# A change to a kernel

A Trainium2 kernel in raw Bass. Each change is traced through the code before it is run; then its result is given, and at the end why.

## The inputs

From the reference program:

~~~python
kernel_name = 'mk_flamingo_gated_d1_seqx_r2_81eb84'
~~~

The reference program's inputs, by name, type and shape:

~~~text
x: float32 [8, 512, 512]
ctx_1024: float32 [8, 512, 512]
g_xattn: float32 [1]
g_ffn: float32 [1]
L0_xattn_Wq_c: float32 [512, 512]
L0_xattn_bq_c: float32 [512]
L0_xattn_Wk_s: float32 [512, 512]
L0_xattn_bk_s: float32 [512]
L0_xattn_Wv_s: float32 [512, 512]
L0_xattn_bv_s: float32 [512]
L0_xattn_Wq_s: float32 [512, 512]
L0_xattn_bq_s: float32 [512]
L0_xattn_Wk_c: float32 [512, 512]
L0_xattn_bk_c: float32 [512]
L0_xattn_Wv_c: float32 [512, 512]
L0_xattn_bv_c: float32 [512]
L0_xattn_Wg: float32 [512, 1024]
L0_xattn_bg: float32 [512]
L0_ffn_router_w: float32 [512, 8]
L0_ffn_router_b: float32 [8]
L0_ffn_expert_w: float32 [8, 512, 512]
L0_ffn_expert_b: float32 [8, 512]
~~~

## The kernel

This version passes the check below. Parts that the changes do not touch are left out, as marked.

~~~python
from contextlib import ExitStack
import concourse.bass as bass
from concourse import mybir
from concourse.alu_op_type import AluOpType as ALU
F32 = mybir.dt.float32
F32R = mybir.dt.float32r
BF16 = mybir.dt.bfloat16
I32 = mybir.dt.int32
ACT = mybir.ActivationFunctionType
AX = mybir.AxisListType.X
P = 128
B, L, H, E = 8, 512, 512, 8
C = H // P
T = L // P
N = B * L
SCALE = float(H) ** -0.5
EPS = 1e-5
HI, LO = 0, 1
PASSES = ((HI, HI), (HI, LO), (LO, HI))
TILES = (N + E * (P - 1)) // P
SLOTS = E * N + TILES * P
EARLY = 20
ROWS, NORMED, PAIR, BIAS, BANK, OUT = 6, 3, 3, 7, 4, 4
LOADS = 4
SP_LOADS = 4
FIRST_LATE = 14
FILLS = 5
LINE = 16
ROWX = H + LINE
PARTS = 3
WG_S, A_X, A_C, CT, XT, WV_S, WV_C, WG_C, PAIRS = range(9)
LATE = (WG_C, WV_S, WV_C, WG_S)
# ... lines 33 to 35 left out
    def __init__(self, sync, scalar, vector, gpsimd, tensor):
        self.sync, self.scalar, self.vector, self.gpsimd, self.tensor = sync, scalar, vector, gpsimd, tensor
def f32(ap):
    return ap.bitcast(F32)
def gated_attention_and_experts(nc, x, ctx_in, g_xattn, g_ffn, Wq_c, bq_c, Wk_s, bk_s, Wv_s, bv_s,
# ... lines 41 to 45 left out
    x1_dram = nc.dram_tensor("x1_rows", (N + 1, ROWX), F32, kind="Internal").ap()
    x1_early = nc.dram_tensor("x1_rows_early", (N - L, ROWX), F32, kind="Internal").ap()
    list_dram = nc.dram_tensor("token_lists", (SLOTS, LINE), I32, kind="Internal").ap()
    with ExitStack() as top:
        def sb(name, shape, dt=F32):
            return top.enter_context(nc.sbuf_tensor(name, shape, dt))
        k = Shared()
        with ExitStack() as scope:
            k.slot_as_f32 = [scope.enter_context(nc.sbuf_tensor(f"slot{i}_as_f32", [P, 2, C, H], F32)) for i in range(9)]
# ... lines 55 to 60 left out
        k.c_col = sb("c_col", [P, 2, C])
        k.bv_col = sb("bv_col", [P, 2, C])
        k.bg_half = sb("bg_half", [P, C])
        k.tanh_g = sb("tanh_g", [P, 2])
        k.router_parts = sb("router_parts", [P, C, PARTS, E], BF16)
# ... lines 66 to 77 left out
        with nc.sbuf_tensor("pairs_as_f32", [P, 2, 2 * C * L], F32) as pairs_as_f32:
            k.pairs_as_f32 = pairs_as_f32
        k.mm_bank, k.tr_bank, k.u_bank = (
            [top.enter_context(nc.psum_tensor(f"{name}{i}", [P, 512], F32)) for i in range(n)]
# ... lines 82 to 84 left out
                                        bq_s=bq_s, Wk_c=Wk_c, bk_c=bk_c, bv_c=bv_c, bg=bg, g_xattn=g_xattn,
                                        g_ffn=g_ffn, router_w=router_w, router_b=router_b))
        with ExitStack() as scope:
            attention = attention_part(nc, scope, top, k, x_rows, c_rows, x1_dram, x1_early, list_dram, expert_w,
                                       (Wg[:, 0:H], Wv_s, Wv_c, Wg[:, H:2 * H]), weights)
        experts = experts_part(nc, top, k, x1_dram, x1_early, list_dram, out_rows, expert_b, attention)
        with nc.Block(no_gpsimd_drain=True) as block:
            @block.sync
            def _(sp):
                attention.sync(sp, weights.sync(sp), experts.sync(sp))
            @block.scalar
            def _(act):
                attention.scalar(act, weights.scalar(act), experts.scalar(act))
            @block.vector
            def _(dve):
                attention.vector(dve, weights.vector(dve), experts.vector(dve))
            @block.gpsimd
            def _(pool):
                attention.gpsimd(pool, weights.gpsimd(pool), experts.gpsimd(pool))
            @block.tensor
            def _(pe):
                attention.tensor(pe, weights.tensor(pe), experts.tensor(pe))
def product(pe, bank, lhsT, rhs, start=True, stop=True, before=lambda c: None):
    n = 0
    for c in range(C):
        before(c)
        for a, b in PASSES:
            last = pe.matmul(bank, lhsT(a, c), rhs(b, c), start=start and n == 0,
                             stop=stop and n == C * len(PASSES) - 1)
            n += 1
    return last
def await_count(engine, carrier, semaphore, count):
    engine.wait_ge(semaphore, count)
    engine.sem_inc(carrier, 1)
SCALED = 3
WARM = 24
WEIGHTS_STEPS = ("WARM", "B", "W", "ACC", "SC", "AC", "A", "AE", "FOLD", "SM")
def opening_steps():
    names = """WARM0 W00 AC00 W01 XS0 AC01 W02 XS1 W03 B0 XN0 XN1 XS2 XS3 AC02 XT0 XT1 XN2 XN3 ACC00 AC03
               AE00 ACC01 AE01 XT2 XT3 AE02 ACC02 AE03 ACC03 W10 SC00 SC01"""
    return [step_of(name) for name in names.split()]
def step_of(name):
    kind = name.rstrip("0123456789")
    digits = [int(x) for x in name[len(kind):]]
    return kind, 0, digits[0] if len(digits) == 2 else 0, digits[-1]
def weights_part(nc, top, k, x1_dram, list_dram, w):
    arena, ident, desk = k.arena, k.ident, k.slot_as_f32[A_C]
    bank, b_bank, row_bank = k.u_bank, k.mm_bank[0], k.mm_bank[0]
    def sem(name):
        return top.enter_context(nc.semaphore(name))
    place = [0]
    def on_desk(n, rows=P):
        place[0] += n
        return desk[0:rows, HI].rearrange("p c h -> p (c h)")[:, place[0] - n:place[0]]
    folded = [[desk[:, LO, 2 * d + i] for i in range(2)] for d in range(2)]
    b_rows, b_cols, ones = on_desk(P, 7 * C), on_desk(4 * C), on_desk(P)
    b_product, b_const = on_desk(2 * C), on_desk(2)
    g_raw, zeros = on_desk(2), on_desk(ROWX // LINE, LINE)
    in_parts = on_desk(3 * C * E).rearrange("p (n c e) -> p n c e", n=3, c=C)
    router_sb, router_rest = in_parts[:, 0], in_parts[:, 1:3]
    rank_i, tile_i, list_i = (on_desk(n).bitcast(I32) for n in (E, TILES, E))
    scaled = [on_desk(H) for _ in range(SCALED)]
    fill_i = k.slot_as_f32[WG_S][:, HI].rearrange("p c h -> p (c h)")[:, 0:SLOTS // P // FILLS * LINE].bitcast(I32)
    raw = [[k.slot_as_f32[WG_C][:, 0], k.slot_as_f32[WG_C][:, 1]],
           [k.slot_as_f32[CT][:, HI], k.slot_as_f32[CT][:, LO]]]
    pair = [[arena[:, WG_S], arena[:, PAIRS]], [arena[:, WV_S], arena[:, WV_C]]]
    raw_loaded, raw_loaded_2 = [sem(f"raw_loaded{c}") for c in range(C)], sem("raw_loaded_of_2")
    b_loaded, small_loaded, filled, drams_filled = sem("b_loaded"), sem("small_loaded"), sem("filled"), sem("drams_filled")
    consts, scalars_ready = sem("consts"), sem("scalars_ready")
    pool_chain, dve_links = sem("w_pool_chain"), sem("w_dve_chain")
    b_tr, b_ready = sem("b_transposed"), sem("b_ready")
    nat_hi, nat_lo = sem("nat_hi"), sem("nat_lo")
    scaled_up, folded_up, folded_col = sem("scaled_up"), sem("folded_up"), sem("folded_col")
    router_split = sem("router_split")
    group_mm, group_hi, group_lo = sem("w_group_mm"), sem("w_group_hi"), sem("w_group_lo")
    fold_mm, fold_read = sem("fold_mm"), sem("fold_read")
    VECTORS = ("bk_s", "bq_c", "bk_c", "bq_s", "bv_s", "bv_c", "bg")
    SMALL = 16 * 5
    def column(d, n, c):
        return b_cols[:, C * (2 * d + n) + c:C * (2 * d + n) + c + 1]
    def sync(sp):
        def load_first(c):
            for i, name in enumerate(("Wq_c", "Wk_s")):
                sp.dma_start(raw[0][i][:, c], w[name][c * P:(c + 1) * P, :]).then_inc(raw_loaded[c], 16)
        def load_second():
            for i, name in enumerate(("Wq_s", "Wk_c")):
                sp.dma_start(raw[1][i], w[name].rearrange("(c p) h -> p c h", p=P)).then_inc(raw_loaded_2, 16)
        def load_small():
            for i, g in enumerate(("g_xattn", "g_ffn")):
                sp.dma_start(g_raw[:, i:i + 1], w[g].partition_broadcast(P),
                             allow_slow_non_contiguous=True).then_inc(small_loaded, 16)
            sp.dma_start(router_sb, w["router_w"].rearrange("(c p) e -> p c e", p=P),
                         allow_slow_non_contiguous=True).then_inc(small_loaded, 16)
            sp.dma_start(k.router_b[:], w["router_b"].partition_broadcast(P)).then_inc(small_loaded, 16)
            sp.wait_ge(filled, 1)
            sp.dma_start(x1_dram[N:N + 1, :].rearrange("o (p n) -> (o p) n", p=LINE), zeros).then_inc(small_loaded, 16)
        return load_first, load_second, load_small
    def scalar(act):
        for i, b in enumerate(VECTORS):
            act.dma_start(b_rows[C * i:C * i + C], w[b].rearrange("(c p) -> c p", p=P)).then_inc(b_loaded, 16)
        evicted, added = [0], [0]
        def run(step):
            kind, _, d, i = step
            if kind == "W":
                if d == 0:
                    act.wait_ge(raw_loaded[i], 32)
                elif i == 0:
                    act.wait_ge(raw_loaded_2, 32)
                for n in range(2):
                    act.activation(pair[d][n][:, HI, i], raw[d][n][:, i], ACT.Copy).then_inc(nat_hi, 1)
            elif kind == "SC":
                for n in range(d + 1):
                    if i == 0 and n == 0 and d == 0:
                        act.wait_ge(b_ready, 1)
                    to = folded[d][n]
                    if i > 0:
                        to = scaled[added[0] % SCALED]
                        if added[0] >= SCALED:
                            act.wait_ge(folded_up, added[0] - SCALED + 1)
                        added[0] += 1
                    act.activation(to, raw[d][n][:, i], ACT.Copy, scale=column(d, n, i)).then_inc(scaled_up, 1)
            elif kind == "SM":
                act.wait_ge(small_loaded, SMALL)
                act.activation(k.tanh_g[:], g_raw, ACT.Tanh).then_inc(scalars_ready, 1)
            elif kind == "FOLD" and i != 1:
                act.wait_ge(fold_read, i + 1)
            elif kind == "AE":
                evicted[0] += 1
                if d == 1 and i == 0:
                    act.wait_ge(router_split, 2 * PARTS - 1)
                act.wait_ge(group_mm, evicted[0])
                act.activation(arena[:, A_X + d, HI, i], bank[i][:], ACT.Copy).then_inc(group_hi, 1)
        def fill_lists(n):
            if n == 0:
                act.wait_ge(filled, 2)
            act.dma_start(list_dram.rearrange("(f p n) o -> f p (n o)", f=FILLS, p=P)[n], fill_i).then_inc(drams_filled, 16)
        def lists_filled():
            act.wait_ge(drams_filled, 16 * FILLS)
        return run, fill_lists, lists_filled
    def gpsimd(pool):
        done = [0]
        def then(ins):
            done[0] += 1
            ins.then_inc(pool_chain, 1)
            pool.wait_ge(pool_chain, done[0])
# ... lines 230 to 242 left out
        then(pool.iota(list_i, pattern=[[N, E]], base=0, channel_multiplier=0))
# ... lines 244 to 249 left out
        def run(step):
            kind, _, d, c = step
            if kind == "SC" and c > 0:
                for i in range(d + 1):
                    n = added[0]
                    if d == 0:
                        pool.wait_ge(scaled_up, c + 1)
                    else:
                        pool.wait_ge(scaled_up, C + 2 * c + i + 1)
                    if c > 1:
                        pool.wait_ge(folded_up, n - d)
                    pool.tensor_tensor(folded[d][i], folded[d][i], scaled[n % SCALED], ALU.add).then_inc(folded_up, 1)
                    added[0] += 1
            elif kind == "FOLD" and c == 2:
                pool.wait_ge(group_mm, C)
                pool.memset(fill_i, N).then_inc(filled, 1)
        def lists_filled():
            pool.wait_ge(drams_filled, 16 * FILLS)
        return run, lists_filled
    def vector(dve):
        links = [0]
        def then(ins):
            links[0] += 1
            ins.then_inc(dve_links, 1)
            dve.wait_ge(dve_links, links[0])
        def split_router():
            rest = router_sb
            for part in range(PARTS):
                dve.tensor_copy(k.router_parts[:, :, part], rest).then_inc(router_split, 1)
                dve.wait_ge(router_split, 2 * part + 1)
                if part < PARTS - 1:
                    dve.tensor_tensor(router_rest[:, part], rest, k.router_parts[:, :, part],
                                      ALU.subtract).then_inc(router_split, 1)
                    dve.wait_ge(router_split, 2 * part + 2)
                    rest = router_rest[:, part]
        def run(step):
            kind, _, d, i = step
            if kind == "B":
                dve.wait_ge(b_tr, 1)
                then(dve.tensor_copy(b_cols, b_bank[:, 0:4 * C]))
                dve.tensor_copy(k.bv_col[:].rearrange("p d c -> p (d c)"), b_bank[:, 4 * C:6 * C])
                dve.tensor_scalar(k.bg_half[:], b_bank[:, 6 * C:7 * C], 0.5, None, ALU.mult).then_inc(b_ready, 1)
                by_direction = b_cols.rearrange("p (d i c) -> p d i c", d=2, i=2)
                product_of = b_product.rearrange("p (d c) -> p d c", d=2)
                then(dve.tensor_tensor(product_of, by_direction[:, :, 0], by_direction[:, :, 1], ALU.mult))
                then(dve.reduce_sum(b_const, product_of, axis=AX))
            elif kind == "ACC":
                dve.wait_ge(raw_loaded[i], 32)
                if i == 0:
                    ins = dve.tensor_scalar(folded[0][1], raw[0][1][:, i], column(0, 1, i), None, ALU.mult)
                else:
                    dve.wait_ge(folded_col, i)
                    ins = dve.scalar_tensor_tensor(folded[0][1], raw[0][1][:, i], column(0, 1, i), folded[0][1],
                                                   ALU.mult, ALU.add)
                ins.then_inc(folded_col, 1)
            elif kind == "W":
                for n in range(2):
                    dve.wait_ge(nat_hi, 8 * d + 2 * i + n + 1)
                    dve.tensor_tensor(pair[d][n][:, LO, i], raw[d][n][:, i], f32(pair[d][n][:, HI, i]),
                                      ALU.subtract).then_inc(nat_lo, 1)
            elif kind == "SM":
                dve.wait_ge(scalars_ready, 1)
                split_router()
            elif kind == "FOLD":
                dve.wait_ge(fold_mm, i + 1)
                if i != 1:
                    ins = dve.tensor_copy(k.c_col[:, i // 2], bank[3][:, 0:C])
                if i != 0:
                    dve.tensor_scalar(k.u_const[:, i // 2:i // 2 + 1], bank[3][:, C:C + 1], SCALE, None, ALU.mult)
                    ins = dve.tensor_copy(k.u_row[:, i // 2], row_bank[:])
                ins.then_inc(fold_read, 1)
                dve.wait_ge(fold_read, i + 1)
            elif kind == "AE":
                dve.wait_ge(group_hi, C * d + i + 1)
                dve.tensor_tensor(arena[:, A_X + d, LO, i], bank[i][:], f32(arena[:, A_X + d, HI, i]),
                                  ALU.subtract).then_inc(group_lo, 1)
        return run
    def tensor(pe):
        def run(step):
            kind, _, d, i = step
            if kind == "B":
                pe.wait_ge(consts, 2)
                pe.wait_ge(b_loaded, 16 * len(VECTORS))
                pe.transpose(b_bank[:, 0:7 * C], b_rows, ident[0:7 * C, 0:7 * C]).then_inc(b_tr, 1)
            elif kind == "AC":
                pe.wait_ge(nat_lo, 2 * i + 2)
                for m in range(C):
                    for n, (a, b) in enumerate(PASSES):
                        last = pe.matmul(bank[m][:], pair[0][0][:, a, i, m * P:(m + 1) * P], pair[0][1][:, b, i],
                                         start=i == 0 and n == 0, stop=i == C - 1 and n == len(PASSES) - 1)
                    if i == C - 1:
                        last.then_inc(group_mm, 1)
            elif kind == "A":
                if i == 0:
                    pe.wait_ge(nat_lo, 16)
                    pe.wait_ge(group_lo, C)
                if i == 3:
                    pe.wait_ge(fold_read, 3)
                product(pe, bank[i][:], lambda a, c: pair[1][0][:, a, c, i * P:(i + 1) * P],
                        lambda b, c: pair[1][1][:, b, c]).then_inc(group_mm, 1)
            elif kind == "FOLD":
                if i == 0:
                    pe.wait_ge(folded_col, C)
                    pe.wait_ge(group_lo, C)
                else:
                    pe.wait_ge(folded_up, (C - 1, 3 * (C - 1))[i - 1])
                    pe.wait_ge(fold_read, i)
                at = i // 2
                if i != 1:
                    for m in range(C):
                        last = pe.matmul(bank[3][:, m:m + 1], folded[at][1][:, m * P:(m + 1) * P], ones[:, 0:1],
                                         start=True, stop=True)
                if i != 0:
                    pe.matmul(bank[3][:, C:C + 1], ones, b_const[:, at:at + 1], start=True, stop=True)
                    last = pe.matmul(row_bank[:], ones, folded[at][0], start=True, stop=True)
                last.then_inc(fold_mm, 1)
            elif kind == "WARM":
                pe.wait_ge(consts, 1)
                for n in range(WARM):
                    pe.transpose(b_bank[:, 0:P], ident[:], ident[:])
        return run
    part = Part(sync, scalar, vector, gpsimd, tensor)
# ... lines 372 to 375 left out
    def one(kind, rel, d, i):
        return [(kind, rel, d, i)]
# ... lines 378 to 422 left out
def steps_of_the_last_gate(cur, load):
    gather = lambda *ns: [("GA", 0, 0, n) for n in ns]
    s = gather(0, 1, 2) + load(16, 17) + cur("U", 1, 3) + [("EL", 0, 0, 6)] + load(18, 19)
    s += cur("GC", 0, 0) + load(20, 21) + cur("ND", 0, 0) + cur("ND", 0, 1)
    s += cur("GC", 0, 1) + load(22, 23) + cur("ND", 0, 2) + cur("ND", 0, 3)
    s += cur("GC", 0, 2) + load(24, 25) + cur("GC", 0, 3) + load(26, 27) + [("EL", 0, 0, 7)] + gather(3, 4)
    s += cur("GS", 0, 0) + [("TN", 0, 0, 0)] + load(28) + cur("GS", 0, 1) + load(29, 30)
    return s + cur("GS", 0, 2) + load(31) + [("TP", 0, 0, 0)] + cur("GS", 0, 3)
IN_PLACES = {("C", 0): (0, 1), ("C", 2): (0, 2), ("X", 2): (0, 3),
             ("C", 1): (1, 1), ("C", 3): (1, 2), ("X", 3): (1, 3),
             ("X", 0): (2, 1), ("X", 1): (2, 2)}
IN_PLACES_FIRST = {("C", 0): (0, 2), ("C", 3): (0, 3), ("C", 1): (1, 3), ("C", 2): (2, 2)}
IN_LOADS = (3, 3, 2)
def steps_after():
    names = """GA5 T0 M0 M1 MX0 MX1 T1 BS0 M2 M3 T2 NM0 BS1 MX2 T3 NT0 NM1 MX3 BS2 T4 NR0 BS3 T5 LG0 LR0 NT1 NM2 NR1
               T6 LG1 LR1 NT2 NM3 NR2 T7 LG2 LR2 NT3 NR3 T8 LG3 LR3 RT0 IW0 T9 RK0 T10 TB3 RS1
               T11 TB4 RS2 T12 TB5 RS3 TB6 LI0"""
    names = names.split() + [f"T{n}" for n in range(13, TILES)] + ["END0"]
    return [(name.rstrip("0123456789"), 0, 0, int(name.lstrip("ABCDEFGHIJKLMNOPQRSTUVWXYZ"))) for name in names]
EXPERTS_STEPS = ("TB", "GA", "IW", "TN", "TP", "T", "LI", "END")
EXPERT_ORDER = (A_X, WV_S, A_C, CT, XT, WV_C, PAIRS, WG_C)
def attention_part(nc, scope, top, k, x_rows, c_rows, x1_dram, x1_early, list_dram, expert_w,
                   late_weights, weights):
    arena, ident, ones_bf, before_bf = k.arena, k.ident, k.ones_bf, k.before_bf
    u_row, u_const, c_col, bv_col = k.u_row, k.u_const, k.c_col, k.bv_col
    bg_half, tanh_g, router_parts = k.bg_half, k.tanh_g, k.router_parts
    rank_of_e, list_end = k.rank_of_e, k.list_end
    minus_half, token_ids, in_tile = k.minus_half, k.token_ids, k.in_tile
    junk, bn_x, mv_x, row_next = k.junk, k.bn_x, k.mv_x, k.row_next
    def sb(name, shape, dt=F32):
        return scope.enter_context(nc.sbuf_tensor(name, shape, dt))
    def sem(name):
        return top.enter_context(nc.semaphore(name))
# ... lines 456 to 479 left out
    def part_of_rows(i, part):
        if part < 2:
            return normed_t[:, part]
        return (normed, diff)[i % 2][:, 0:H // 2].bitcast(BF16).rearrange("p (c t) -> p c t", c=C)
# ... lines 484 to 495 left out
        sem(n) for n in ("tanh_done", "kept_ready", "nd_ready", "nd_used", "mix_done"))
# ... lines 497 to 501 left out
        sem(n) for n in ("shifted", "l_exp_done", "one_hot_ready", "ranks_read", "slots_ready", "gate_ready"))
# ... lines 503 to 513 left out
    def per_dir(b, d, i):
        return 8 * b + 4 * d + i + 1
    def per_batch(b, i):
        return 4 * b + i + 1
    def per_slot(b, t):
        return 2 * b + t // 2 + 1
    def tile(i):
        return slice(i * P, (i + 1) * P)
    def place_of(kind, b, t):
        places = IN_PLACES_FIRST if isinstance(b, int) and b == 0 else IN_PLACES
        return places[kind, t][0]
    def loads_of(kind, b, t):
        places = IN_PLACES_FIRST if isinstance(b, int) and b == 0 else IN_PLACES
        buf, nth = places[kind, t]
        return 16 * (IN_LOADS[buf] * b + nth)
    def x_of(b, t):
        if isinstance(b, int) and b == 0:
            return k.pairs_as_f32[:, 1, t * H:(t + 1) * H]
        return in_tile[:, place_of("X", b, t), 0:H]
    def c_of(b, t):
        if isinstance(b, int) and b == 0 and t == T - 1:
            return k.slot_as_f32[WG_S][:, LO, 0]
        return in_tile[:, place_of("C", b, t), 0:H]
    def x_is_loaded(engine, b, t):
        if isinstance(b, int) and b == 0:
            engine.wait_ge(first_x_loaded[t // 2], 32)
        else:
            engine.wait_ge(in_loaded[place_of("X", b, t)], loads_of("X", b, t))
    def keys_of(d):
        return CT if d == 0 else XT
    def queries_of(d):
        return XT if d == 0 else CT
    def expert_chunk(n):
        return EXPERT_ORDER[n // C], n % C
    slot_of_gs = k.slot_as_f32[WG_S][:].rearrange("p a c h -> p (a c h)")
    def x1_of(b, i):
        if isinstance(b, int) and b == B - 1 and i > 0:
            return slot_of_gs[:, (OUT + i - 1) * H:(OUT + i) * H]
        return x1_tile[:, i % 2]
# ... lines 553 to 556 left out
        elif place in (WV_S, WV_C, XT):
# ... lines 558 to 566 left out
    def tr_bank_of(step):
        kind, rel, d, i = step
        if kind in ("M", "WT") or kind in ("NT", "CT", "XT") and rel == 0:
            return tr_bank[i % 2]
        return tr_bank[0 if kind in ("PT", "RK") else 1]
    IN_MM = ("Q", "V", "S", "G")
    IN_TR = ("PT", "CT", "XT", "M", "NT", "RK", "WT")
    class Banks:
        def __init__(self):
            self.n = 0
        def take(self, step):
# ... lines 578 to 586 left out
            if kind not in IN_MM:
                return None
            self.n += 1
            return mm_bank[(self.n - 1) % 2]
    def wait_readers(pe, b, step):
        kind, rel, d, i = step
# ... lines 593 to 600 left out
        elif kind in ("G", "GS"):
# ... lines 602 to 615 left out
        def rows(b, t):
            return bass.ds(b * L + t * P, P)
        def after_x(b, t):
            await_count(sp, waits_passed_sp, xt_tr, per_batch(b, t))
            await_count(sp, waits_passed_sp, x_dotted, per_batch(b, t))
        def after_c(b, t):
            await_count(sp, waits_passed_sp, ct_tr, per_batch(b, t))
            await_count(sp, waits_passed_sp, c_dotted, per_batch(b, t))
        def load_x(b, t):
            buf = place_of("X", b, t)
            sp.dma_start(in_tile[:, buf, 0:H], x_rows[rows(b, t), :]).then_inc(in_loaded[buf], 16)
        def load_c(b, t):
            buf = place_of("C", b, t)
            sp.dma_start(c_of(b, t), c_rows[rows(b, t), :]).then_inc(in_loaded[buf], 16)
        def load_residual(b, t):
            await_count(sp, waits_passed_sp, x1_stored[t % 2], 16 * (per_slot(b, t) - 1))
            await_count(sp, waits_passed_sp, x1_copied[t % 2], 16 * (per_slot(b, t) - 1))
            await_count(sp, waits_passed_sp, normed_ready, per_batch(b, t) - 2)
            sp.dma_start(x1_tile[:, t % 2], x_rows[rows(b, t), :]).then_inc(res_loaded[t % 2], 16)
        def load_first_residual(b):
            sp.dma_start(x1_tile[:, 0], x_rows[rows(b, 0), :]).then_inc(res_loaded[0], 16)
        def load_residual_after_the_mix(b):
            await_count(sp, waits_passed_sp, mix_done, 4 * b + 4)
            sp.dma_start(x1_tile[:, 1], x_rows[rows(b, 1), :]).then_inc(res_loaded[1], 16)
        def store_x1(b, t, last=False):
            sp.wait_ge(x1_done, per_batch(b, t))
            sp.dma_start(x1_dram[rows(b, t), 0:H], x1_of(b, t)).then_inc(x1_stored[t % 2], 16)
            if not last:
                sp.dma_start(x1_early[rows(b, t), 0:H], x1_of(b, t)).then_inc(x1_copied[t % 2], 16)
        def store_stats(b, last=False):
            def to(dram):
                return dram[bass.ds(b * L, L), H:ROWX].rearrange("(t p) s -> p t s", p=P)
            sp.wait_ge(gate_ready, b + 1)
            sp.wait_ge(normed_ready, 4 * b + 4)
            sp.dma_start(to(x1_dram), stats_lines).then_inc(stats_stored, 16)
            if not last:
                sp.dma_start(to(x1_early), stats_lines).then_inc(stats_copied, 16)
        def end_batch(b):
            store_x1(b, 0)
            store_x1(b, 1)
            load_residual(b, 2)
            load_residual(b, 3)
            store_x1(b, 2)
            store_x1(b, 3)
# ... lines 660 to 675 left out
        def load_rest_of_c(b):
            after_c(b, 0)
            load_c(b, 2)
            after_c(b, 1)
            load_c(b, 3)
        def load_rest_of_x(b):
            after_x(b, 0)
            load_x(b, 1)
            after_c(b, 2)
            load_x(b, 2)
            after_c(b, 3)
            load_x(b, 3)
        load_first, load_second, load_small = weights_run
        def load_first_x(t):
            sp.dma_start(x_of(0, t), x_rows[rows(0, t), :]).then_inc(first_x_loaded[t // 2], 16)
# ... lines 691 to 748 left out
    def tensor(pe, weights_run, experts_run):
        weights_group_lo, weights_router_split = weights.group_lo, weights.router_split
        held = {"mm0": None, "mm1": None, "tr0": None, "tr1": None}
        products = [0]
        def take(b, step, before_loop):
# ... lines 754 to 766 left out
        def transposes(bank, block_of):
            for n in range(4):
                last = pe.transpose(bank[:, tile(n)], block_of(n), ident[:])
            return last
        def run(b, steps):
            here = turn[0]
            for step in steps:
# ... lines 774 to 779 left out
                if kind == "Q":
                    if i == 0 and d == 0:
                        pe.wait_ge(xt_lo, 4 * b + 4)
                    product(pe, bank[:], lambda a, c: arena[:, A_X + d, a, c, tile(i)],
                            lambda p, c: arena[:, queries_of(d), p, c], before=lambda c: (
                                pe.wait_ge(weights_group_lo, C * d + c + 1) if i == 0 and here == 0 else None
                            )).then_inc(q_mm, 1)
                elif kind == "V":
# ... lines 788 to 791 left out
                elif kind == "S":
# ... lines 793 to 796 left out
                    product(pe, bank[:], lambda a, c: q_pair[:, a, c, tile(i)],
                            lambda p, c: arena[:, keys_of(d), p, c],
                            before=lambda c: pe.wait_ge(q_lo, per_dir(b, d, c)) if i == 0 else None
                            ).then_inc(s_mm, 1)
                elif kind == "PT":
# ... lines 802 to 819 left out
                elif kind == "G":
                    def attended_is_there(d):
                        return lambda c: pe.wait_ge(u_lo, per_dir(b, d, c)) if i == 0 else None
                    if here == 0 and i == 0:
                        pe.wait_ge(wt_lo, 4 * C)
# ... lines 825 to 838 left out
                elif kind == "GS":
                    product(pe, bank[:], lambda a, c: arena[:, WG_S, a, c, tile(i)],
                            lambda p, c: q_pair[:, p, c], start=False,
                            before=lambda c: pe.wait_ge(u_lo, per_dir(b, 1, c)) if i == 0 else None
                            ).then_inc(g_mm, 1)
                elif kind == "WT":
# ... lines 845 to 860 left out
                elif kind == "LG":
# ... lines 862 to 871 left out
                    last.then_inc(lg_mm, 1)
                elif kind in WEIGHTS_STEPS:
                    if kind == "FOLD" and i == 1:
                        pe.wait_ge(q_lo, per_dir(0, 0, 2))
                    weights_run(step)
# ... lines 877 to 900 left out
    def scalar(act, weights_run, experts_run):
        banks = Banks()
        run_weights, fill_lists, lists_filled = weights_run
        def run(b, steps, first=False):
            for kind, rel, d, i in steps:
                bb = b + rel
                bank = banks.take((kind, rel, d, i))
                if kind == "Q":
                    act.wait_ge(q_mm, per_dir(b, d, i))
                    if first and d == 0 and i == 0:
                        run_weights(("FOLD", 0, 0, 0))
                    act.activation(q_pair[:, HI, i], bank[:], ACT.Identity,
                                   bias=c_col[:, d, i:i + 1]).then_inc(q_hi, 1)
                elif kind == "V":
                    act.wait_ge(v_mm, per_dir(b, d, i))
                    act.activation(v_pair[:, i % 2, HI], bank[:], ACT.Copy).then_inc(v_hi, 1)
                elif kind == "S":
                    if d == 0 and i == 0 and not first:
                        act.wait_ge(m_tr, 4 * b)
                    act.wait_ge(neg_top_ready, per_dir(b, d, i))
                    act.activation(probs[:, i], bank[:], ACT.Exp, bias=neg_top[:, d, i:i + 1], scale=SCALE,
                                   accum_out=p_sum[:, d, i:i + 1]).then_inc(exp_done, 1)
                elif kind == "PT":
                    act.wait_ge(pt_tr, per_dir(b, d, i))
                    act.activation(pt_pair[:, i % 2, HI], bank[:], ACT.Copy).then_inc(pt_hi, 1)
                elif kind == "U" and i == T - 1:
                    to = c2s_pair if d == 0 else q_pair
                    for m in range(C):
                        act.wait_ge(u_mm, per_dir(b, d, m))
                        act.activation(to[:, HI, m], u_bank[m][:], ACT.Identity,
                                       bias=bv_col[:, d, m:m + 1]).then_inc(u_hi, 1)
                elif kind == "KC":
                    if i == 0:
# ... lines 934 to 942 left out
                    act.activation(kept[i], u_bank[i][:], ACT.Identity,
                                   bias=bv_col[:, 0, i:i + 1]).then_inc(kept_ready, 1)
                elif kind in ("G", "GS"):
                    act.wait_ge(g_mm, per_batch(b, i))
                    act.activation(probs[:, i], bank[:], ACT.Tanh, bias=bg_half[:, i:i + 1],
                                   scale=0.5).then_inc(tanh_done, 1)
                elif kind in ("CT", "XT"):
                    done, hi, to = (ct_tr, ct_hi, CT) if kind == "CT" else (xt_tr, xt_hi, XT)
# ... lines 951 to 954 left out
                    act.activation(arena[:, to, HI, :, tile(i)], bank[:].rearrange("p (c t) -> p c t", c=C),
                                   ACT.Copy).then_inc(hi, 1)
                elif kind == "WT":
                    if C <= i < C + FILLS:
# ... lines 959 to 962 left out
                    act.activation(arena[:, LATE[i // C], HI, :, tile(i % C)],
                                   bank[:].rearrange("p (c t) -> p c t", c=C), ACT.Copy).then_inc(wt_hi, 1)
                elif kind == "XN":
                    act.wait_ge(x_scaled, per_batch(bb, i))
                    rows, stat = x_of(bb, i), mv_x[:, i % 2]
                    act.activation(rows, rows, ACT.Identity, bias=stat[:, 1:2],
                                   scale=stat[:, 2:3]).then_inc(x_normed, 1)
                elif kind == "NM":
                    act.wait_ge(x1_scaled, per_batch(bb, i))
                    if i > 1:
                        act.wait_ge(lg_mm, per_batch(bb, i) - 2)
                    act.activation((normed, diff)[i % 2][:], x1_of(bb, i), ACT.Identity, bias=stats[:, i, 1:2],
                                   scale=stats[:, i, 2:3]).then_inc(normed_ready, 1)
                elif kind == "NT":
                    act.wait_ge(nt_tr, per_batch(bb, i))
                    act.activation(part_of_rows(i, 0), bank[:].rearrange("p (c t) -> p c t", c=C),
                                   ACT.Copy).then_inc(nt_first, 1)
                elif kind == "NR":
                    act.wait_ge(nt_rest, per_batch(bb, i))
                    act.activation(part_of_rows(i, 1), bank[:].rearrange("p (c t) -> p c t", c=C),
                                   ACT.Copy).then_inc(nt_second, 1)
                elif kind == "RK":
                    act.wait_ge(shifted, bb + 1)
# ... lines 986 to 988 left out
                elif kind == "EX":
                    e, c = expert_chunk(i)
                    act.wait_ge(ex_loaded[i // C + (1 if i >= E * C - C // 2 else 0)], 16)
                    act.activation(arena[:, e, HI, c], k.slot_as_f32[e][:, LO, c], ACT.Copy).then_inc(ex_hi, 1)
                elif kind in WEIGHTS_STEPS:
                    run_weights((kind, rel, d, i))
                elif kind in EXPERTS_STEPS:
# ... lines 996 to 1005 left out
    def vector(dve, weights_run, experts_run):
        banks = Banks()
        chain = {"base": 0, "n": 0}
        def then(ins):
            chain["n"] += 1
            ins.then_inc(dve_chain, 1)
            dve.wait_ge(dve_chain, chain["base"] + chain["n"])
        def bn_ready(ins):
            then(ins)
            dve.sem_inc(waits_passed_dve, 1)
        def normalise_rows(b, d, i):
            dve.wait_ge(exp_done, per_dir(b, d, i))
            then(dve.reciprocal(p_sum[:, d, i:i + 1], p_sum[:, d, i:i + 1]))
            dve.tensor_scalar(probs[:, i], probs[:, i], p_sum[:, d, i:i + 1], None,
                              ALU.mult).then_inc(probs_ready, 1)
        def low(to, bank, hi, bias=None):
            if bias is None:
                return dve.tensor_tensor(to, bank, f32(hi), ALU.subtract)
            return dve.scalar_tensor_tensor(to, bank, bias, f32(hi), ALU.add, ALU.subtract)
        def run(b, steps, here_first=False):
            for kind, rel, d, i in steps:
                bb = b + rel
                bank = banks.take((kind, rel, d, i))
                if kind == "Q":
                    if here_first and d == 0 and i == 0:
                        weights_run(("FOLD", 0, 0, 0))
                    dve.wait_ge(q_hi, per_dir(b, d, i))
                    low(q_pair[:, LO, i], bank[:], q_pair[:, HI, i], c_col[:, d, i:i + 1]).then_inc(q_lo, 1)
# ... lines 1034 to 1036 left out
                elif kind == "S":
# ... lines 1038 to 1045 left out
                    then(dve.scalar_tensor_tensor(mx[:, d, i:i + 1], mx[:, d, i:i + 1], SCALE,
                                                  row_const[:, d, i:i + 1], ALU.mult, ALU.add))
                    dve.tensor_tensor(neg_top[:, d, i:i + 1], row_const[:, d, i:i + 1],
                                      mx[:, d, i:i + 1], ALU.subtract).then_inc(neg_top_ready, 1)
# ... lines 1050 to 1056 left out
                elif kind == "U" and i == T - 1:
                    to = c2s_pair if d == 0 else q_pair
                    for m in range(C):
                        dve.wait_ge(u_hi, per_dir(b, d, m))
                        low(to[:, LO, m], u_bank[m][:], to[:, HI, m], bv_col[:, d, m:m + 1]).then_inc(u_lo, 1)
                elif kind in ("G", "GS"):
                    dve.wait_ge(tanh_done, per_batch(b, i))
                    dve.wait_ge(nd_ready, per_batch(b, i))
                    mix = probs[:, i]
                    dve.scalar_tensor_tensor(mix, mix, 1.0, u_bank[i][:], ALU.subtract, ALU.mult).then_inc(nd_used, 1)
                    dve.wait_ge(nd_used, per_batch(b, i))
                    dve.scalar_tensor_tensor(mix, mix, -0.5, kept[i], ALU.mult, ALU.add).then_inc(mix_done, 1)
                elif kind == "ND":
                    dve.wait_ge(kept_ready, per_batch(b, i))
                    dve.scalar_tensor_tensor(u_bank[i][:], u_bank[i][:], bv_col[:, 1, i:i + 1], kept[i],
                                             ALU.add, ALU.subtract).then_inc(nd_ready, 1)
                elif kind in ("CT", "XT"):
# ... lines 1074 to 1102 left out
                elif kind == "MX":
# ... lines 1104 to 1108 left out
                    x1 = x1_of(bb, i)
                    dve.scalar_tensor_tensor(x1, bank[:], tanh_g[:, 0:1], x1, ALU.mult, ALU.add).then_inc(x1_done, 1)
                elif kind == "BS":
                    x1 = x1_of(bb, i)
# ... lines 1113 to 1155 left out
                elif kind == "RK":
# ... lines 1157 to 1168 left out
                    dve.tensor_scalar(stats[:, :, 3], l_max[:], tanh_g[:, 1:2], None,
                                      ALU.mult).then_inc(gate_ready, 1)
        then(dve.memset(stats_flat[:], 0.0))
        run(0, opening_steps() + steps_of_a_batch(True, False), here_first=True)
        done = chain["n"]
        chain.update(n=0)
# ... lines 1175 to 1178 left out
        chain.update(base=done + (B - 2) * DVE_LINKS, n=0)
# ... lines 1180 to 1185 left out
    def gpsimd(pool, weights_run, experts_run):
        chain = {"base": 0, "n": 0}
        def then(ins):
            chain["n"] += 1
            ins.then_inc(pool_chain, 1)
            await_count(pool, waits_passed, pool_chain, chain["base"] + chain["n"])
        def deviation(stat):
            mean, var, rstd = stat[:, 0:1], stat[:, 1:2], stat[:, 2:3]
            then(pool.tensor_scalar(rstd, var, EPS, None, ALU.add))
            then(pool.tensor_tensor(rstd, rstd, minus_half[:], ALU.pow))
            return pool.tensor_scalar(var, mean, rstd, -1.0, ALU.mult, ALU.mult)
        def scatter_list(t):
            pool.indirect_dma_start(
                out=list_dram, out_offset=bass.IndirectOffsetOnAxis(ap=slot_i[:, t:t + 1], axis=0),
                in_=token_ids[:, t:t + LINE], in_offset=None).then_inc(listed, 16)
        def run(b, steps, after=False):
            for kind, rel, d, i in steps:
                bb = b + rel
                if kind == "XS":
                    await_count(pool, waits_passed, x_stats, per_batch(bb, i))
                    deviation(mv_x[:, i % 2]).then_inc(x_scaled, 1)
                elif kind == "BS":
                    await_count(pool, waits_passed, x1_stats, per_batch(bb, i))
                    deviation(stats[:, i]).then_inc(x1_scaled, 1)
                elif kind == "RK":
                    await_count(pool, waits_passed, slots_ready, bb + 1)
                    await_count(pool, waits_passed, ids_ready, bb + 1)
                    for t in range(1 if after else T):
                        scatter_list(t)
                elif kind == "RS":
                    scatter_list(i)
                elif kind == "ID":
                    await_count(pool, waits_passed, listed, 16 * T * (bb + 1))
                    pool.tensor_scalar(token_ids[:], token_ids[:], float(L), None, ALU.add).then_inc(ids_ready, 1)
                elif kind in WEIGHTS_STEPS:
                    run_weights((kind, rel, d, i))
                elif kind in EXPERTS_STEPS:
                    experts_run(kind, i)
# ... lines 1224 to 1228 left out
        chain.update(n=0)
# ... lines 1230 to 1233 left out
        chain.update(base=done + (B - 2) * POOL_LINKS, n=0)
# ... lines 1235 to 1251 left out
DVE_LINKS = 42
POOL_LINKS = 16
def experts_part(nc, top, k, x1_dram, x1_early, list_dram, out_rows, expert_b, attention):
    ident, list_start, list_end, tile_no = k.ident, k.list_start, k.list_end, k.tile_no
    weights = k.arena[:, 1:1 + E]
    def sem(name):
        return top.enter_context(nc.semaphore(name))
    place = [0]
    def in_u(n, dt=F32):
        flat = k.u_row[:].rearrange("p d h -> p (d h)")[:, place[0]:place[0] + n]
        place[0] += n
        return flat.bitcast(dt) if dt != F32 else flat
# ... lines 1264 to 1273 left out
    def pair_in(whole, n):
        return whole[:, 2 * H * n:2 * H * (n + 1)].rearrange("p (a c t) -> p a c t", a=2, c=C)
# ... lines 1276 to 1288 left out
        sem(n) for n in ("rows_normed", "rows_transposed", "rows_hi", "rows_lo", "expert_mm", "bias_added", "y_ready"))
    chain_s = sem("e_chain")
    def sync(sp):
        def load_idx(n):
            start = sp.value_load(start_i[0:1, bass.ds(n, 1)], min_val=0, max_val=SLOTS - P)
            sp.dma_start(idx[:, n:n + 1], list_dram[bass.ds(start, P), 0:1], allow_slow_non_contiguous=True
                         ).then_inc(idx_loaded[n // LOADS], 16)
        def load_late_idx(group):
            first = EARLY + LOADS * group
            for n in range(first, min(first + LOADS, TILES)):
                load_idx(n)
# ... lines 1300 to 1313 left out
        def run(kind, i):
            if kind == "IX":
                if i == 0:
                    sp.wait_ge(starts_ready, 1)
                    sp.wait_ge(attention.listed, 16 * T * (B - 1))
                for n in range(LOADS * i, LOADS * i + LOADS):
                    load_idx(n)
            elif kind == "BIAS":
                sp.wait_ge(experts_ready, 1)
                load_bias(0)
            elif kind == "T":
                if i == 0:
                    load_bias(1)
                    load_bias(2)
                if i == 1:
                    for n in range(3, BIAS):
                        load_bias(n)
                if FIRST_LATE < i:
                    load_late_idx(i - FIRST_LATE)
                if i + BIAS - 1 == EARLY:
                    sp.wait_ge(experts_ready, 2)
                if 0 < i <= TILES - BIAS:
                    load_bias(i + BIAS - 1)
            elif kind == "LI":
                sp.wait_ge(starts_ready, 2)
                sp.wait_ge(attention.listed, 16 * T * B)
                load_late_idx(0)
# ... lines 1341 to 1363 left out
        def scatter(n):
            pool.wait_ge(e_out, n + 1)
            pool.indirect_dma_start(out=out_rows, out_offset=bass.IndirectOffsetOnAxis(ap=idx[:, n:n + 1], axis=0),
                                    in_=y[n % OUT], in_offset=None, bounds_check=N - 1,
                                    oob_is_err=False).then_inc(y_stored[n % OUT], 16)
        def run(kind, i):
            if kind == "GA":
                gather(i)
            elif kind == "IW":
                for n in range(EARLY // LOADS):
                    pool.wait_ge(idx_loaded[n], 16 * LOADS)
            elif kind == "T":
                if ROWS <= i + ROWS - 1 < TILES and i > 0:
                    gather(i + ROWS - 1)
                scatter(i)
            elif kind == "END":
                for n in range(OUT):
                    pool.wait_ge(y_stored[n], 16 * len(range(n, TILES, OUT)))
        return run
    def scalar(act):
        def normalise(n):
            if n == 0:
                act.wait_ge(attention.gc_mm, 1)
            elif n == 2:
                act.wait_ge(attention.g_mm, 4 * B)
            elif n >= NORMED:
                act.wait_ge(e_tr, n - NORMED + 1)
            act.wait_ge(row_loaded[n % ROWS], 16 * (n // ROWS + 1))
            rows = row[n % ROWS]
            act.activation(normed[n % NORMED], rows[:, 0:H], ACT.Identity, bias=rows[:, H + 1:H + 2],
                           scale=rows[:, H + 2:H + 3]).then_inc(e_normed, 1)
        def high(n):
            act.wait_ge(e_tr, n + 1)
            act.activation(n_pair[n % PAIR][:, HI], tr_bank[n % 2][:].rearrange("p (c t) -> p c t", c=C),
                           ACT.Copy).then_inc(e_hi, 1)
        def run(kind, i):
            if kind == "TN":
                normalise(0)
            elif kind == "TP":
                high(0)
                normalise(1)
            elif kind == "T":
                if i + 1 < TILES:
                    high(i + 1)
                if i + 2 < TILES:
                    normalise(i + 2)
        return run
    def vector(dve):
        links = [0]
        def then(ins):
            links[0] += 1
            ins.then_inc(chain_s, 1)
            dve.wait_ge(chain_s, links[0])
        def count_tiles(offset):
            then(dve.tensor_tensor(count, list_end[:], list_start[:], ALU.subtract))
            then(dve.tensor_scalar(count, count, 1.0 / P, offset - 0.5 + 0.5 / P, ALU.mult, ALU.add))
            then(dve.tensor_copy(count_i, count))
            then(dve.tensor_copy(count, count_i))
        def sum_up():
            of, to = count, 0
            for d in (1, 2, 4):
                dve.tensor_copy(sums[:, to, 0:d], of[:, 0:d])
                then(dve.tensor_tensor(sums[:, to, d:E], of[:, d:E], of[:, 0:E - d], ALU.add))
                of, to = sums[:, to], 1 - to
            return of
        def look_up(n, ends, weights):
            e_of, t_of, over = e_of_tile[:, 0:n], t_of_tile[:, 0:n], passed[:, 0:n]
            numbers = tile_no[:, 0:n]
            then(dve.tensor_tensor(over, numbers.unsqueeze(2).to_broadcast([P, n, E]),
                                   ends.unsqueeze(1).to_broadcast([P, n, E]), ALU.is_ge))
            then(dve.reduce_sum(e_of, over, axis=AX))
            then(dve.tensor_tensor(over, over, weights.unsqueeze(1).to_broadcast([P, n, E]), ALU.mult))
            then(dve.reduce_sum(t_of, over, axis=AX))
        def starts_of(first, n):
            e_of, t_of, numbers = e_of_tile[:, 0:n], t_of_tile[:, 0:n], tile_no[:, 0:n]
            then(dve.tensor_tensor(t_of, numbers, t_of, ALU.subtract))
            if first:
                then(dve.tensor_scalar(t_of, t_of, taken[:, 0:1], None, ALU.add))
            then(dve.tensor_scalar(t_of, t_of, float(P), None, ALU.mult))
            then(dve.scalar_tensor_tensor(t_of, e_of, float(N), t_of, ALU.mult, ALU.add))
            dve.tensor_copy(start_i[:, first:first + n], t_of).then_inc(starts_ready, 1)
            then(dve.tensor_scalar(e_of, e_of, E - 1.0, None, ALU.min))
            dve.tensor_copy(expert_i[:, first:first + n], e_of).then_inc(experts_ready, 1)
# ... lines 1447 to 1471 left out
        def low(n):
            dve.wait_ge(e_hi, n + 1)
            pair = n_pair[n % PAIR]
            dve.tensor_tensor(pair[:, LO], tr_bank[n % 2][:].rearrange("p (c t) -> p c t", c=C), f32(pair[:, HI]),
                              ALU.subtract).then_inc(e_lo, 1)
        def add_bias(n):
            dve.wait_ge(bias_loaded[n % BIAS], 16 * (n // BIAS + 1))
            dve.wait_ge(row_loaded[n % ROWS], 16 * (n // ROWS + 1))
            rows, rest = row[n % ROWS], bias[n % BIAS]
            dve.scalar_tensor_tensor(rest, rest, rows[:, H + 3:H + 4], rows[:, 0:H],
                                     ALU.mult, ALU.add).then_inc(e_biased, 1)
        def finish(n):
            dve.wait_ge(e_biased, n + 1)
            dve.wait_ge(e_mm, n + 1)
            if n >= OUT:
                dve.wait_ge(y_stored[n % OUT], 16 * (n // OUT))
            dve.scalar_tensor_tensor(y[n % OUT], y_bank[n % BANK][:], row[n % ROWS][:, H + 3:H + 4], bias[n % BIAS],
                                     ALU.mult, ALU.add).then_inc(e_out, 1)
        def run(kind, i):
            if kind == "TB":
                make_table(i)
            elif kind == "TP":
                low(0)
            elif kind == "T":
                if i + 1 < TILES:
                    low(i + 1)
                add_bias(i)
                finish(i)
        return run
    def tensor(pe):
        def transpose_rows(n):
            pe.wait_ge(e_normed, n + 1)
            if n < 2:
                pe.wait_ge(attention.tanh_done, 4 * B - C + n + 1)
            else:
                pe.wait_ge(e_lo, n - 1)
            for c in range(C):
                last = pe.transpose(tr_bank[n % 2][:, c * P:(c + 1) * P], normed[n % NORMED][:, c * P:(c + 1) * P],
                                    ident[:])
            last.then_inc(e_tr, 1)
        def run(kind, i):
            if kind == "TP":
                transpose_rows(0)
            elif kind == "T":
                if i == 0:
                    pe.wait_ge(experts_ready, 1)
                    pe.wait_ge(attention.ex_lo, E * C)
                if i == EARLY:
                    pe.wait_ge(experts_ready, 2)
                e = pe.value_load(expert_i[0:1, bass.ds(i, 1)], min_val=0, max_val=E - 1)
                if i + 1 < TILES:
                    transpose_rows(i + 1)
                pe.wait_ge(e_lo, i + 1)
                if i < BANK:
                    pe.wait_ge(attention.nd_used, 4 * B - BANK + i + 1)
                else:
                    pe.wait_ge(e_out, i - BANK + 1)
                product(pe, y_bank[i % BANK][:], lambda a, c: n_pair[i % PAIR][:, a, c],
                        lambda b, c: weights[:, bass.ds(e, 1), b, c].rearrange("p o d -> p (o d)")
                        ).then_inc(e_mm, 1)
        return run
    return Part(sync, scalar, vector, gpsimd, tensor)
_INS = ["x", "ctx_1024", "g_xattn", "g_ffn", "L0_xattn_Wq_c", "L0_xattn_bq_c", "L0_xattn_Wk_s", "L0_xattn_bk_s",
# ... lines 1535 to 1537 left out
def kernel(**inputs):
# ... lines 1539 to 1544 left out
    for name in _INS:
        a = _np.ascontiguousarray(inputs[name])
        arrays[f"in_{name}"] = a
        args.append(nc.dram_tensor(f"in_{name}", a.shape, _mybir.dt.from_np(a.dtype), kind="ExternalInput").ap())
    args.append(nc.dram_tensor("out", (B, L, H), _mybir.dt.float32, kind="ExternalOutput").ap())
# ... lines 1550 to 1553 left out
~~~

## The check

Each version is built for the chip and then run in the instruction-level simulator with its race detector on. The run must end, and the outputs must be finite and agree with the reference within bounds. A version can fail by a data race, a semaphore race, a deadlock, NaN or inf, wrong values, a read of memory that it has not written, or a refusal by the build. The simulator fills memory that was never written with NaN and refuses most reads of bytes that still belong to an earlier tile. The race detector takes semaphore waits and drains, with what follows from them, as order. Queue order serves between TensorE's matmuls and transposes, except in the row-tile case below; on another engine it does not order a compute instruction's write after an earlier compute instruction's read, whatever the distance. It also counts as data races, when nothing orders them, two engines on one PSUM bank and 32-partition quadrant, reads included; two matmuls from different row tiles of one tiling mode into one bank and quadrant; and two Pool instructions in which different Q7 cores both read or both write the same 16 partitions, the cores being counted from each operand's start partition. A wait on an engine's compute instruction covers its earlier compute instructions. Most reads of SBUF or PSUM bytes last written under another tensor's name are refused, padding included.

## Change 1, to the kernel above

~~~diff
--- before.py
+++ after.py
@@ -118,10 +118,10 @@
     engine.sem_inc(carrier, 1)
 SCALED = 3
 WARM = 24
-WEIGHTS_STEPS = ("WARM", "B", "W", "ACC", "SC", "AC", "A", "AE", "FOLD", "SM")
+WEIGHTS_STEPS = ("WARM", "B", "BC", "W", "ACC", "SC", "AC", "A", "AE", "FOLD", "SM")
 def opening_steps():
     names = """WARM0 W00 AC00 W01 XS0 AC01 W02 XS1 W03 B0 XN0 XN1 XS2 XS3 AC02 XT0 XT1 XN2 XN3 ACC00 AC03
-               AE00 ACC01 AE01 XT2 XT3 AE02 ACC02 AE03 ACC03 W10 SC00 SC01"""
+               AE00 ACC01 AE01 XT2 XT3 AE02 ACC02 AE03 ACC03 W10 SC00 SC01 BC0"""
     return [step_of(name) for name in names.split()]
 def step_of(name):
     kind = name.rstrip("0123456789")
@@ -185,7 +185,12 @@
         evicted, added = [0], [0]
         def run(step):
             kind, _, d, i = step
-            if kind == "W":
+            if kind == "B":
+                act.wait_ge(b_tr, 1)
+                act.activation(b_cols, b_bank[:, 0:4 * C], ACT.Copy)
+                act.activation(k.bv_col[:].rearrange("p d c -> p (d c)"), b_bank[:, 4 * C:6 * C], ACT.Copy)
+                act.activation(k.bg_half[:], b_bank[:, 6 * C:7 * C], ACT.Copy, scale=0.5).then_inc(b_ready, 1)
+            elif kind == "W":
                 if d == 0:
                     act.wait_ge(raw_loaded[i], 32)
                 elif i == 0:
@@ -284,11 +289,8 @@
                     rest = router_rest[:, part]
         def run(step):
             kind, _, d, i = step
-            if kind == "B":
-                dve.wait_ge(b_tr, 1)
-                then(dve.tensor_copy(b_cols, b_bank[:, 0:4 * C]))
-                dve.tensor_copy(k.bv_col[:].rearrange("p d c -> p (d c)"), b_bank[:, 4 * C:6 * C])
-                dve.tensor_scalar(k.bg_half[:], b_bank[:, 6 * C:7 * C], 0.5, None, ALU.mult).then_inc(b_ready, 1)
+            if kind == "BC":
+                dve.wait_ge(b_ready, 1)
                 by_direction = b_cols.rearrange("p (d i c) -> p d i c", d=2, i=2)
                 product_of = b_product.rearrange("p (d c) -> p d c", d=2)
                 then(dve.tensor_tensor(product_of, by_direction[:, :, 0], by_direction[:, :, 1], ALU.mult))
@@ -296,6 +298,7 @@
             elif kind == "ACC":
                 dve.wait_ge(raw_loaded[i], 32)
                 if i == 0:
+                    dve.wait_ge(b_ready, 1)
                     ins = dve.tensor_scalar(folded[0][1], raw[0][1][:, i], column(0, 1, i), None, ALU.mult)
                 else:
                     dve.wait_ge(folded_col, i)
~~~

### Trace

**Step 1. The hunks.**
- Hunk 1: adds the kind "BC" to `WEIGHTS_STEPS` and appends `BC0` to the opening steps, after `SC01`.
- Hunk 2: ScalarE gains step "B": a wait on `b_tr`, three Copy activations from `b_bank` (= `k.mm_bank[0]`) into `b_cols`, `k.bv_col` and `k.bg_half`, the last with `scale=0.5` and the increment of `b_ready`.
- Hunk 3: VectorE loses those three copies, its `b_tr` wait and one `dve_links` link. The `b_product` and `b_const` work moves from step B0 to step BC0, behind `dve.wait_ge(b_ready, 1)`.
- Hunk 4: VectorE step ACC with `i == 0` gains `dve.wait_ge(b_ready, 1)`.

**Step 2. Parsing and dispatch.** `step_of("BC0")` gives kind "BC", digits [0], so ("BC", 0, 0, 0). TensorE and ScalarE reach `weights_run` or `run_weights` through `kind in WEIGHTS_STEPS`, and neither has a BC branch, so nothing is emitted. GpSimd's `run` matches only SC and FOLD. ScalarE's `banks.take` counts only kinds in `IN_MM`, and B and BC are not among them. Parts of `take`, of TensorE's `run` and VectorE's dispatch line are left out. On ScalarE, "B" matches no earlier printed kind and reaches the new branch.

**Step 3. Operand legality.** The three activations read fp32 PSUM and write fp32 SBUF. Shapes: `b_cols` is [128, 16] against columns 0:16; `bv_col` flattened is [128, 8] against 16:24; `bg_half` is [128, 4] against 24:28. The transpose writes columns 0:28 on 128 partitions, so every column read is written. The Trainium skill, "PSUM — Partial Sum Buffer", lists ScalarE as a reader of PSUM. Copy with a scale already appears as `ACT.Copy, scale=column(d, n, i)`, and the activation computes func(scale × in + bias), so 0.5 × bg comes out as before. No new buffer is allocated.

**Step 4. ScalarE's read of `b_bank` against the transpose.** TensorE: `pe.transpose(b_bank[:, 0:7 * C], ...).then_inc(b_tr, 1)`. ScalarE: `act.wait_ge(b_tr, 1)`. The WARM transposes into the same bank come earlier on TensorE and are covered by that wait. `b_tr` has one increment and, after the change, one waiter. Closed by the wait.

**Step 5. Can the new waits form a cycle?** ScalarE order: W00, W01, W02, W03, B0, XN0. `b_tr` needs TensorE to pass WARM0, AC00, AC01, B0. AC00 waits `nat_lo` ≥ 2 and AC01 `nat_lo` ≥ 4. These come from VectorE W00 and W01, which wait `nat_hi` ≥ 1..4 from ScalarE W00 and W01, both ahead of B0. B0 also waits `consts` ≥ 2 from GpSimd's set-up and `b_loaded` ≥ 112 from seven DMAs issued at the head of ScalarE's stream. None lies behind ScalarE's B0. VectorE's ACC00 waits `b_ready` ≥ 1, and ScalarE's B0 needs nothing from VectorE later than W01. BC0 repeats a wait already met. No cycle among the printed lines.

**Step 6. Readers of `b_cols`.** The writer is now ScalarE's first activation; `b_ready` rides on the third, and the check counts a wait on a compute instruction as covering that engine's earlier compute instructions.
- VectorE ACC00 reads `column(0, 1, 0)` = column 4, after the new wait. ACC01..ACC03 read columns 5..7 later on the same queue.
- VectorE BC0 reads all 16 columns after its own wait.
- ScalarE SC00 reads column 0 as a scale, a same-engine read after write. `act.wait_ge(b_ready, 1)` under `i == 0 and n == 0 and d == 0` stands before it and now waits on ScalarE's own increment, which is a semaphore order. Later SC steps follow that wait.

`b_ready` has a single increment, so value 1 is unambiguous.

**Step 7. Readers of `bv_col` and `bg_half`.** ScalarE reads them in U, KC, G and GS, all in the batch steps after SC00's wait. VectorE reads `bv_col` in U and ND, after ACC00's wait. Both engines have seen `b_ready` before the first read.

**Step 8. Who writes `b_bank` next?** `mm_bank[0]` is also `row_bank` and the bank of the first Q, V, S or G step. Before the change the reader was VectorE at B0; now it is ScalarE at B0. Question: is TensorE's next write ordered after ScalarE's three reads? No opening step after B0 writes that bank on TensorE: AC uses `u_bank`, XT takes `tr_bank`. FOLD with `i == 0` waits `folded_col` ≥ 4, whose increments follow `b_ready` on VectorE. The first Q waits `xt_lo` ≥ 4 and `group_lo` ≥ 1; `group_lo` 1 comes from VectorE AE00, which stands after ACC00 and so after the `b_ready` wait. The `row_bank` matmul at FOLD 1 comes after FOLD 0 on TensorE. Each path passes through `b_ready`. VectorE's own reads of that bank also fall after ACC00, so two engines do not meet on it.

**Step 9. The move of `b_const` from B0 to BC0.** Writer: `then(dve.reduce_sum(b_const, product_of, axis=AX))`, now in the last opening step. Reader: `pe.matmul(bank[3][:, C:C + 1], ones, b_const[:, at:at + 1], ...)` at FOLD 1 and FOLD 2. No semaphore is dedicated to it. Question: does `folded_col` ≥ 4 still cover the write? It does not: ACC03 now precedes BC0. The other waits at FOLD 1 are `pe.wait_ge(fold_read, i)` with i = 1, and `pe.wait_ge(q_lo, per_dir(0, 0, 2))` = 3. `fold_read` 1 is raised by VectorE's FOLD 0, run inside the first Q step under `here_first`, or at a FOLD step of the batch list. `q_lo` 3 comes from VectorE's Q step 2 of batch 0. Neither FOLD nor Q is in the opening list, and VectorE runs `opening_steps() + steps_of_a_batch(True, False)`, so both follow BC0. `then` makes VectorE wait for the reduce to complete before going on. The write is therefore ordered before the matmul. FOLD 2 waits `fold_read` ≥ 2, later still. FOLD 0 does not read `b_const`.

**Step 10. The desk's lifetime.** `b_cols`, `b_product` and `b_const` live in `slot_as_f32[A_C]`, which ScalarE overwrites at AE with d = 1. BC0 now reads and writes the desk later than before. AE1x waits `group_mm` ≥ 5.., raised by TensorE's A steps, and `router_split` ≥ 5 at i = 0. `router_split` comes from VectorE's SM step, absent from the opening list and so after BC0; AE11..AE13 follow that wait on ScalarE. The first BC accesses touch bytes under the desk's name that ScalarE wrote at B0. Closed by `act.wait_ge(router_split, 2 * PARTS - 1)`.

**Step 11. `dve_links`.** The count drops from three links to two in this step. `links` is a running counter incremented with each `then`, and no other printed line waits on it. `DVE_LINKS = 42` belongs to `dve_chain`, a different semaphore.

**Step 12. Weighing.** No printed line leaves an access unordered, and the values are the same copies. The riskiest new access is TensorE's read of the later-written `b_const` at FOLD 1, closed by `pe.wait_ge(fold_read, i)` and the `q_lo` wait. Next is the reuse of `mm_bank[0]`, closed by the added `dve.wait_ge(b_ready, 1)` in ACC00. The remaining doubt lies in the left-out dispatch and batch order. The version is expected to pass.

Verdict before the run: it passes the check (chance of passing: 88 in 100).

### Result

The version passed the check. It also gave the right result on a Trainium2 chip.

## Why change 1 passed

A near version failed with a data race:

~~~text
PsumBankConflict: PSUM bank conflict (core 0): Activation READ(mm0) and the earlier DVE READ(mm0) both use PSUM bank 0, partitions 0-31, and nothing orders them: the earlier instruction is DVE instruction #14 and engine Activation is only synchronized with DVE instructions through #5.
Prior Instruction I-2472 : DVE TensorCopy wait:S[b_transposed]>=1 out=[dt.float32@slot2_as_f32_set+128:[[4096, 128], [1, 16]]] in=[dt.float32@mm0_set:[[512, 128], [1, 16]]]  update:S[b_ready]++1
Current Instruction I-1574 : ACT Activation wait:S[b_transposed]>=1 out=[dt.float32@bv_col_set:[[8, 128], [1, 8]]] in=[dt.float32@mm0_set+16:[[512, 128], [1, 8]], 0, 1, 0] func=ActivationFunctionType.Copy 
~~~

From that version to this one:

~~~diff
--- before.py
+++ after.py
@@ -154,5 +154,4 @@
     pool_chain, dve_links = sem("w_pool_chain"), sem("w_dve_chain")
     b_tr, b_ready = sem("b_transposed"), sem("b_ready")
-    b_rest = sem("b_rest")
     nat_hi, nat_lo = sem("nat_hi"), sem("nat_lo")
     scaled_up, folded_up, folded_col = sem("scaled_up"), sem("folded_up"), sem("folded_col")
@@ -189,6 +188,7 @@
             if kind == "B":
                 act.wait_ge(b_tr, 1)
+                act.activation(b_cols, b_bank[:, 0:4 * C], ACT.Copy)
                 act.activation(k.bv_col[:].rearrange("p d c -> p (d c)"), b_bank[:, 4 * C:6 * C], ACT.Copy)
-                act.activation(k.bg_half[:], b_bank[:, 6 * C:7 * C], ACT.Copy, scale=0.5).then_inc(b_rest, 1)
+                act.activation(k.bg_half[:], b_bank[:, 6 * C:7 * C], ACT.Copy, scale=0.5).then_inc(b_ready, 1)
             elif kind == "W":
                 if d == 0:
@@ -290,9 +290,6 @@
         def run(step):
             kind, _, d, i = step
-            if kind == "B":
-                dve.wait_ge(b_tr, 1)
-                dve.tensor_copy(b_cols, b_bank[:, 0:4 * C]).then_inc(b_ready, 1)
+            if kind == "BC":
                 dve.wait_ge(b_ready, 1)
-            elif kind == "BC":
                 by_direction = b_cols.rearrange("p (d i c) -> p d i c", d=2, i=2)
                 product_of = b_product.rearrange("p (d c) -> p d c", d=2)
@@ -302,4 +299,5 @@
                 dve.wait_ge(raw_loaded[i], 32)
                 if i == 0:
+                    dve.wait_ge(b_ready, 1)
                     ins = dve.tensor_scalar(folded[0][1], raw[0][1][:, i], column(0, 1, i), None, ALU.mult)
                 else:
~~~

The weakest place is PSUM bank `mm_bank[0]` at step B. All three reads of `b_bank` (columns 0:16, 16:24, 24:28) stand on ScalarE behind one `act.wait_ge(b_tr, 1)`. VectorE reaches that bank only after `dve.wait_ge(b_ready, 1)` in ACC00, and `b_ready` rides on the last ScalarE read.

The near version left `dve.tensor_copy(b_cols, b_bank[:, 0:4 * C])` on VectorE (I-2472) and gave the `bv_col` copy to ScalarE (I-1574). Both waited only for the transpose (`b_transposed` ≥ 1), so nothing ordered one against the other. The columns were disjoint and both accesses were reads, yet the message counts bank 0, partitions 0-31, as a conflict. The Trainium skill, "PSUM — Partial Sum Buffer", states the same rule as measured on trn2: two engines on one bank and quadrant collide, reads against reads and disjoint columns included, when they overlap in time. The near version on a chip: not run.

The `bv_col` activation also stands in the passing version. It is protected by the added `act.activation(b_cols, b_bank[:, 0:4 * C], ACT.Copy)`, which replaces VectorE's read. In the original kernel all three reads were on VectorE. With ScalarE now writing `b_cols`, the wait in ACC00 orders VectorE's read of `column(0, 1, i)`; a version without it was not run.

The trace in hindsight. Step 8 decided it: it followed `b_bank` from ScalarE's reads through `b_ready` to each later TensorE write and found that VectorE's reads of the bank follow ACC00. It gave the two-engine rule one sentence, and Step 12 ranked `b_const` as riskier, while the near version broke on the bank. No step's conclusion is found false; Step 9's list of the other waits at FOLD 1 leaves out `folded_up` ≥ 3, which is raised by GpSimd. Steps 2 and 8 rested partly on left-out dispatch and bank-choice lines. Steps 9 and 10 rested on FOLD, Q and SM being absent from the opening list, with `steps_of_a_batch` left out. The simulator pass settles those doubts for the check.

To carry over. When PSUM evacuation copies move from one engine to another, list every read of that bank that hangs on the producer's semaphore. Two engines released by the same wait, and not otherwise ordered, collide on a bank and quadrant even as readers of disjoint columns, so the reads should sit on one engine, be ordered between them (by a semaphore, for example) or use different banks or quadrants.
